# Long convolution, spike-masked attention, then table-chosen attention and feed-forward steps

A Trainium2 kernel in raw Bass, and a series of changes to it. Each change is traced through the code, then its result is given.

The kernel runs a convolution with normalisation, one masked attention over 16 batches, and then a `While` loop on each engine whose steps come from a table in `tab`. In attention the PE writes scores to `bank[b % 4]`, DVE or ACT brings them to a ring of `sh` buffers, Pool shifts them by the row maximum, and the PE turns them into banks 4 and 5 for `Exp` on ACT. `weigh_pe` then multiplies by `v` into the two `YBANKS`, and the DVE divides by the sums. Each engine has its own instruction stream; `s_S`, `s_cp`, `s_nm`, `s_sh`, `s_T` and `s_P` order the attention chain. PSUM tasks are counted by `s_task` when filled and by `s_da` or `s_dd` when drained, with owner strings such as `LATTF` telling which engine drains each task.

## The inputs

The reference program's inputs, by name, type and shape:

~~~text
x: float32 [16, 32, 16, 16]
L0_conv_weight_comp: float32 [32, 169]
L0_conv_kpe: float32 [1, 1, 51, 51]
L1_attn_Wq: float32 [32, 32]
L1_attn_bq: float32 [32]
L1_attn_Wk: float32 [32, 32]
L1_attn_bk: float32 [32]
L1_attn_Wv: float32 [32, 32]
L1_attn_bv: float32 [32]
L1_attn_Wo: float32 [32, 32]
L1_attn_bo: float32 [32]
L1_attn_Ws: float32 [32, 1]
L1_attn_bs: float32 [1]
L1_ffn_ffn_w1: float32 [33, 19, 32, 128]
L1_ffn_ffn_b1: float32 [33, 19, 128]
L1_ffn_ffn_w2: float32 [33, 19, 128, 32]
L1_ffn_ffn_b2: float32 [33, 19, 32]
L1_ffn_wq: float32 [33, 19, 32, 32]
L1_ffn_wk: float32 [33, 19, 32, 32]
L1_ffn_wv: float32 [33, 19, 32, 32]
L1_ffn_wo: float32 [33, 19, 32, 32]
L1_ffn_attn_mask: bool [33, 19]
L1_ffn_ffn_mask: bool [33, 19]
~~~

## The kernel

This version passes the check below. Parts that the changes do not touch are left out, as marked.

~~~python
import numpy as np
import concourse.bass as bass
from concourse import mybir
from contextlib import ExitStack
F32 = mybir.dt.float32
BF16 = mybir.dt.bfloat16
I32 = mybir.dt.int32
U32 = mybir.dt.uint32
U8 = mybir.dt.uint8
U16 = mybir.dt.uint16
ALU = mybir.AluOpType
ACT = mybir.ActivationFunctionType
AX = mybir.AxisListType
P = 128
B, C, HW = 16, 32, 16
S = HW * HW
NH = S // P
NG = B * C // P
GB = B // NG
KS = 51
R = KS // 2
YH = P // HW
NE = 3 * YH
NQ = 9
# ... lines 25 to 27 left out
NCK = C // C8
NB = 2 * HW - 1
NOPS, NSTEPS, HID = 19, 33, 128
SCALE = float(np.float32(1.0 / np.sqrt(C)))
DECAY = float(np.exp(np.float32(-0.1)))
NEG = -1e30
FLOOR = -1e29
NONE = 4 * NSTEPS
CG = C // GB
NV = 8
LIF_ITERS = 10
LIF_BLOCKS = -(-S // LIF_ITERS)
# ... lines 40 to 46 left out
def constants():
# ... lines 48 to 59 left out
    rank = np.tile(NOPS - np.arange(NOPS, dtype=np.float32), (P, 1))
# ... lines 61 to 73 left out
    c["spread"] = np.tile(np.repeat(np.eye(GB, dtype=np.float32), C, axis=1), (NV, 1))
    c["identf"] = ident
    return c
def build(nc, d):
    with ExitStack() as ctx:
        def sb(name, shape, dt=F32):
            return ctx.enter_context(nc.sbuf_tensor(name, shape, dt))
        def sem(name):
            return ctx.enter_context(nc.semaphore(name))
# ... lines 83 to 85 left out
        def part(t, n):
            a = t[:, at[0]:at[0] + n]
            at[0] += n
            return a
# ... lines 90 to 133 left out
        invg = sb("invg", [C, NG, C])
        invs = sb("invs", [C, NG, S])
        hT = sb("hT", [P, NG, S])
        outT = sb("outT", [P, NG, S])
        qT = sb("qT", [P, NG, S])
        v = sb("v", [P, NH, B, C])
        relu = big[:, 0:GB * NG * S].rearrange("p (q g s) -> p q g s", q=GB, g=NG)
        probT = [big[:, (GB * NG + NH * i) * S:(GB * NG + NH * (i + 1)) * S].rearrange("p (h s) -> p h s", h=NH)
                 for i in range(B)]
        NSH = 8
        sh = [sb(f"shifted{i}", [P, NH, S]) for i in range(NSH)]
        nmax = sb("nmax", [P, B, NH])
        sinv = sb("sinv", [P, NG, S])
        yn = sb("yn", [P, NG, S])
        negm = sb("negm", [P, NH, S])
        wl1 = sb("wl1", [P, 2 * C + 5])
        wqr, wkr = wl1[:, 0:C], wl1[:, C:2 * C]
        wsr, bqr, bkr, bsr, bor = (wl1[:, 2 * C + i:2 * C + i + 1] for i in range(5))
        wl2 = sb("wl2", [C, GB * C + C + 1])
# ... lines 153 to 183 left out
        NWA = 2 * GB * C + 2 * C
# ... lines 185 to 190 left out
        tabd = nc.dram_tensor("step_table", [NOPS, NSTEPS + 1], I32)
        psum = ctx.enter_context(nc.psum_tensor("bank", [P, 8 * 512], F32))
# ... lines 193 to 225 left out
        def wait(eng, s, base, k):
            if type(base) is int and base + k <= 0:
                return
            eng.wait_ge(s, base + k)
        RING = 2
        NPAIR = B // 2
        YBANKS = (6, 7)
        NT = NE // 4
        TBANK = [(0, 1, 5, 7, 6)[n % 5] for n in range(3 * NT)] + [(0, 1, 5, 7)[n % 4] for n in range(NT)]
        STATS = 4
        CBANK = (2, 2, 3, 3, 2, 3, 0, 1)
        CDRAIN = "AADDADAD"
        TOKENS = (4, 6)
        WVO = (bank[2], bank[3])
        SPAREB = bank[0]
        WARM = 20
        TOEP = "AADADA" + "ADAADA" + "ADADAD" + "ADADAD"
        CONVT = "DD"
        PRE = "A" + "A" + "AD" + "A" + "AAAA" + "AAAA" + "AAAA" + "D" + "AA"
        ATTY = "DDDD"
        RESY = "DDDD"
        CENTREB = (1, 2, 3, 6)
        VARB = (0, 4, 5, 7)
        LPRE = "AAAA" + "ADAD"
        FF = "ADAD" + "ADAD" + "AAAD"
        K_CONVT = 0
        K_WVO = K_CONVT + len(CONVT)
        K_PRE = K_WVO + 2
        K_CUR = K_PRE + NH
        K_Q = K_CUR + 1
        K_V = K_Q + 2 * NG
        K_CNT = K_V + NG
        K_RES = K_CNT + 1
        K_ATT = K_RES + NH
        STATIC = CONVT + PRE + RESY
        assert K_ATT + NG == len(STATIC)
        LATT = LPRE + ATTY
        SPARE = 7
        LATTF = LPRE + ATTY[:NG - 1] + "AAAA" + ATTY[-1] + "AA" + "ADAD" + "AD"
        K_HF = len(LPRE) + NG - 1
        HBANK = ((0, 1, 2, 3), (6, 5, 7, 4))
        TOKEN0 = bank[4]
        FIRST0 = bank[0]
        ZBANK = (0, 1, 2, 3)
        PBANK = (4, 5)
        FIRSTP = (1, 2)
        def count(who, owners):
            return sum(o == who for o in owners)
        class Tasks:
            def __init__(self, owners, at=0, a=0, d=0, y0=len(LPRE)):
                self.owners, self.at, self.a, self.d, self.y0 = owners, at, a, d, y0
            def bank(self, k):
                return bank[YBANKS[(k - self.y0) % 2] if k >= self.y0 else 8 - RING + k % RING]
            def fill_wait(self, pe, k):
                if k >= RING:
                    who = self.owners[k - RING]
                    n = count(who, self.owners[:k - RING + 1])
                    wait(pe, s_da if who == "A" else s_dd, self.a if who == "A" else self.d, n)
                elif k == 0:
                    wait(pe, s_da, self.a, 0)
                    wait(pe, s_dd, self.d, 0)
            def filled(self, eng, k):
                wait(eng, s_task, self.at, k + 1)
            def drained(self, eng, k):
                wait(eng, s_da, self.a, count("A", self.owners[:k]))
                wait(eng, s_dd, self.d, count("D", self.owners[:k]))
        st = Tasks(STATIC, y0=K_ATT)
        def rep(ap, n):
            p, m = ap.shape
            return ap.unsqueeze(1).broadcast_to([p, n, m])
        def flat(ap):
            names = "abcd"[:len(ap.shape) - 1]
            return ap.rearrange(f"p {' '.join(names)} -> p ({' '.join(names)})")
        def placed(eng, g):
            return eng.tensor_tensor(invs[:, g, :].rearrange("p (k x) -> p k x", k=NV), rep(invg[:, g, :], NV), chosen[:, :, :], ALU.mult)
# ... lines 301 to 313 left out
        def next_step(eng, step, reg_r, reg_op, reg_code):
            r = eng.snap(reg_r) + 1
            eng.wait_ge(s_op, r)
            eng.reg_alu(reg_r, reg_r, 1, ALU.add)
            eng.reg_load(reg_op, opi[0:1, 0:1])
            op = eng.snap(reg_op, min_val=0, max_val=NOPS - 1)
            eng.reg_load(reg_code, tab[0:1, bass.ds(op * (NSTEPS + 1) + (NSTEPS - 1) - step, 1)])
        @block.sync
        def _(sp):
            sp.dma_start(ident, d["identf"]).then_inc(s_id, 16)
            sp.dma_start(flat(wx[:, 0:1, :, :]), d["wx"][:, 0:NQ * HW]).then_inc(s_wx0, 16)
            sp.dma_start(flat(wx[:, 1:, :, :]), d["wx"][:, NQ * HW:]).then_inc(s_wx, 16)
            sp.dma_start(flat(xrev[:, :, :, :]).rearrange("p (h n) -> p h n", h=NH),
                         d["xrev"].rearrange("(h p) n -> p h n", p=P)).then_inc(s_xrev, 16)
            sp.dma_start(constf[:, :], d["constf"]).then_inc(s_cf, 16)
            sp.dma_start(wl1[:, :], d["wl1"]).then_inc(s_wl1, 16)
            sp.dma_start(wl2[:, :], d["wl2"]).then_inc(s_wl2, 16)
            sp.dma_start(flat(xin[:, :, :, :]).rearrange("p (h n) -> p h n", h=NH),
                         d["xtok"].rearrange("(h p) n -> p h n", p=P)).then_inc(s_xin, 16)
            sp.dma_start(masks8[:, :, :], d["masks"]).then_inc(s_tabl, 16)
            sp.dma_start(flat(maskc[:, :, :]), d["maskc"]).then_inc(s_mask, 16)
            sp.dma_start(flat(gather[:, :, :]), d["gather"]).then_inc(s_gather, 16)
            sp.dma_start(flat(chosen[:, :, :]), d["chosen"]).then_inc(s_chosen, 16)
            sp.dma_start(spread[:, :], d["spread"]).then_inc(s_spread, 16)
            sp.wait_ge(s_tabi, 1)
            sp.dma_start(tabd[:, :], tabi[:, :]).then_inc(s_tabmove, 16)
            sp.wait_ge(s_tabmove, 16)
            sp.dma_start(tab[0:1, :], tabd[:, :].rearrange("n m -> (n m)").unsqueeze(0)).then_inc(s_tabmove, 16)
            reg_f = sp.alloc_register("sp_ffn_loads")
            sp.reg_mov(reg_f, 16)
            reg_code, reg_op, reg_step, reg_kind, reg_r = (
                sp.alloc_register("sp_" + n) for n in ("code", "op", "step", "kind", "round"))
            sp.reg_mov(reg_r, 1)
            sp.wait_ge(s_tabmove, 32)
            sp.wait_ge(s_op, 1)
            sp.reg_load(reg_op, opi[0:1, 0:1])
            op = sp.snap(reg_op, min_val=0, max_val=NOPS - 1)
            sp.reg_load(reg_code, tab[0:1, bass.ds(op * (NSTEPS + 1) + NSTEPS, 1)])
            with sp.While(lambda: sp.snap(reg_code) < NONE):
                sp.reg_alu(reg_step, reg_code, 2, ALU.logical_shift_right)
                sp.reg_alu(reg_kind, reg_code, 3, ALU.bitwise_and)
                b = sp.snap(reg_step, min_val=0, max_val=NSTEPS - 1)
                kind = sp.snap(reg_kind)
                op = sp.snap(reg_op, min_val=0, max_val=NOPS - 1)
                n = b * NOPS + op
                r = sp.snap(reg_r)
                sp.dma_start(wa[:, :], d["wa"][bass.ds(n, 1), :, :].rearrange("o p n -> (o p) n")).then_inc(s_wA, 16)
                sp.dma_start(wf[:, :], d["wf"][bass.ds(n, 1), :, :].rearrange("o p n -> (o p) n")).then_inc(s_wF, 16)
                f = sp.snap(reg_f)
                sp.wait_ge(s_wA, r * 16)
                sp.wait_ge(s_wF, f)
                r = sp.snap(reg_r) + 1
                sp.wait_ge(s_op, r)
                sp.reg_alu(reg_r, reg_r, 1, ALU.add)
                sp.reg_alu(reg_f, reg_f, 16, ALU.add)
                sp.reg_load(reg_op, opi[0:1, 0:1])
                op = sp.snap(reg_op, min_val=0, max_val=NOPS - 1)
                sp.reg_load(reg_code, tab[0:1, bass.ds(op * (NSTEPS + 1) + (NSTEPS - 1) - b, 1)])
            for i in range(2):
                sp.wait_ge(s_fin, 2 * i + 1)
                sp.dma_start(d["out"].rearrange("(g p) s -> p g s", p=P)[:, 2 * i:2 * i + 2, :],
                             outT[:, 2 * i:2 * i + 2, :]).then_inc(s_out, 16)
            sp.wait_ge(s_out, 32)
        def attention_pool(pool, masked, between, reg_att=None):
            for b in range(B):
                if masked:
                    pool.wait_ge(s_nm, b + 1)
                else:
                    att = pool.snap(reg_att) + 1
                    pool.wait_ge(s_nm, att)
                    pool.reg_alu(reg_att, reg_att, 1, ALU.add)
                for ih in range(NH):
                    last = nc.gpsimd.tensor_scalar(sh[b % NSH][:, ih, :], sh[b % NSH][:, ih, :], -1.0 if masked else 1.0,
                                                   nmax[:, b, ih:ih + 1], ALU.mult, ALU.add)
                last.then_inc(s_sh, 1)
                between(b)
        @block.gpsimd
        def _(pool):
            nc.gpsimd.memset(ones256[:, :], 1.0 / S).then_inc(s_zero, 1)
            nc.gpsimd.memset(eps[:, :], 1e-5).then_inc(s_zero, 1)
            nc.gpsimd.memset(onesb[:, :], 1.0).then_inc(s_zero, 1)
            nc.gpsimd.memset(dsum[:, :], 0.0).then_inc(s_zero, 1)
            nc.gpsimd.memset(onesq[:, :], 1.0)
            nc.gpsimd.memset(onesc[:, :], 1.0)
            nc.gpsimd.memset(tiny[:, :], 1e-30).then_inc(s_zero, 1)
            for ck in (1, 2, 3):
                filter_rows(ck, pool, nc.gpsimd.tensor_tensor, s_filtP)
            pool.wait_ge(s_id, 16)
            wait(pool, s_da, 0, count("A", STATIC[:K_PRE]))
            pool.wait_ge(s_cf, 16)
            nc.gpsimd.tensor_tensor(bdv[:, :], wvo[:, :], blk, ALU.mult).then_inc(s_bdv, 1)
            for g in range(NG):
                wait(pool, s_da, 0, count("A", STATIC[:K_V + g + 1]))
                for h in range(NH):
                    vg = v[:, h, g * GB:(g + 1) * GB, :]
                    nc.gpsimd.tensor_tensor(vg, vg, rep(bvo[:, :], GB), ALU.add).then_inc(s_vb, 1)
            def residual(g):
                wait(pool, s_dd, 0, count("D", STATIC[:K_ATT + g + 1]))
                wait(pool, s_da, 0, count("A", STATIC[:K_ATT]))
                nc.gpsimd.tensor_tensor(outT[:, g, :], outT[:, g, :], yn[:, g, :], ALU.add).then_inc(s_resP, 1)
            def residuals(b):
                if b >= 12 and (b - 12) % 3 == 0:
                    residual((b - 12) // 3)
# ... lines 417 to 437 left out
            with pool.While(lambda: pool.snap(reg_code) < NONE):
# ... lines 439 to 443 left out
                with pool.If(kind >= 2):
                    def place_weights(b):
                        if b == 10:
                            r = pool.snap(reg_r)
                            pool.wait_ge(s_wF, r * 16)
                            nc.gpsimd.tensor_tensor(loaded[:, :], eps[0:1, :], eps[0:1, :], ALU.add).then_inc(s_seen2, 1)
                            nc.gpsimd.tensor_copy(wfs[:, :], wf[:, :]).then_inc(s_w1z, 1)
                    attention_pool(pool, False, place_weights, reg_att)
                next_step(pool, b, reg_r, reg_op, reg_code)
        def product_pe(pe, t, k, lhsT, rhs, cols):
            t.fill_wait(pe, k)
            pe.matmul(t.bank(k)[:, 0:cols], lhsT, rhs, start=True, stop=True).then_inc(s_task, 1)
# ... lines 456 to 460 left out
        def strip(b):
            q = b % GB
            return b // GB, slice(q * C, (q + 1) * C), (q * C, 0)
        def score_pe(pe, b, h, keys):
            g, rows, at_row = strip(b)
            mm = pe.matmul(bank[b % 4][:, h * S:(h + 1) * S], qT[rows, g, h * P:(h + 1) * P], keys[rows, g, :],
                           start=True, stop=True, tile_position=at_row)
            if h == NH - 1:
                mm.then_inc(s_S, 1)
        def scores_pe(pe, bs, keys):
            for h in range(NH):
                for b in bs:
                    score_pe(pe, b, h, keys)
        def turn_pe(pe, base, b):
            wait(pe, s_sh, base, b + 1)
            if b >= 2:
                wait(pe, s_P, base, b - 1)
            for jh in range(NH):
                for ih in range(NH):
                    mm = pe.transpose(bank[4 + b % 2][:, jh * S + ih * P:jh * S + (ih + 1) * P],
                                      sh[b % NSH][:, ih, jh * P:(jh + 1) * P], ident)
            mm.then_inc(s_T, 1)
        def weigh_pe(pe, base, t, k0, g):
            t.drained(pe, k0 + max(g - 1, 0))
            if t is st and g == 0:
                pe.wait_ge(s_vb, NG * NH)
            wait(pe, s_P, base, GB * (g + 1))
            out = bank[YBANKS[g % 2]]
            for jh in range(NH):
                for q in range(GB):
                    b = g * GB + q
                    pe.matmul(out[q * C:(q + 1) * C, 0:S], v[:, jh, b, :], probT[b][:, jh, :],
                              start=(jh == 0), stop=(jh == NH - 1), tile_position=(0, q * C))
            if t is st:
                pe.matmul(out[:, S:2 * S], onesq[:, :], tiny[:, :], start=True, stop=False)
            for jh in range(NH):
                for q in range(GB):
                    mm = pe.matmul(out[q * C:(q + 1) * C, S:2 * S], onesc[:, :], probT[g * GB + q][:, jh, :],
                                   start=t is not st and jh == 0, stop=(jh == NH - 1), tile_position=(0, q * C))
            mm.then_inc(s_task, 1)
        def attention_pe(pe, base, t, k0, keys, ahead, masked):
            ahead()
            for g in range(NG):
                if g + 1 < NG:
                    wait(pe, s_nm if masked else s_cp, base, GB * (g + 1) - (0 if masked else B))
                    scores_pe(pe, range(GB * (g + 1), GB * (g + 2)), keys)
                for q in range(GB):
                    turn_pe(pe, base, GB * g + q)
                    if q == 1 and g:
                        weigh_pe(pe, base, t, k0, g - 1)
        @block.tensor
        def _(pe):
            def keep_clock(n):
                for h in range(NH + 1):
                    if h:
                        pe.wait_ge(s_lnc, NH * n + h)
                    spare(SPAREB, SPARE)
            def spare(into, n):
                for i in range(n):
                    pe.matmul(into, ident[:, 0:P // 2].bitcast(BF16), constf[:, 0:2 * P].bitcast(BF16), start=True, stop=True)
# ... lines 521 to 523 left out
            def toeplitz(ck):
                for i in range(NT):
# ... lines 526 to 531 left out
                    if TBANK[n] in TBANK[:n]:
                        last = max(m for m in range(n) if TBANK[m] == TBANK[n])
                        pe.wait_ge(s_toepA if TOEP[last] == "A" else s_toepD, count(TOEP[last], TOEP[:last + 1]))
                    for u in range(4):
                        a0 = 4 * i + 3 - u
# ... lines 537 to 638 left out
            def first_token0():
                pe.wait_ge(s_resP, 1)
                pe.wait_ge(s_cen, 1)
                pe.wait_ge(s_nm, B)
                pe.matmul(FIRST0[0:1, C:2 * C], outT[:, 0, 0:1], centre[:, 0:C], start=True, stop=True).then_inc(s_row0, 1)
            attention_pe(pe, 0, st, K_ATT, kt, before_spikes, True)
            first_token0()
            def centred(g):
                if g < 2:
                    pe.wait_ge(s_resP, g + 1)
                else:
                    pe.wait_ge(s_resD, g - 1)
                pe.matmul(bank[CENTREB[g]][:, 0:S], centre[:, :], outT[:, g, :], start=True, stop=True).then_inc(s_rc, 1)
            def variance(g):
                pe.wait_ge(s_rq, g + 1)
                for k in range(NV):
                    mm = pe.matmul(bank[VARB[g]][0:C, 0:C], gather[:, k, :], sqT[:, g, k * C:(k + 1) * C],
                                   start=(k == 0), stop=(k == NV - 1))
                mm.then_inc(s_rv, 1)
            def scale(g):
                if g == NG - 1:
                    pe.wait_ge(s_ri2, 1)
                else:
                    pe.wait_ge(s_ri3, g + 1)
                pe.matmul(bank[VARB[g]][:, S:2 * S], spread[:, :], invs[:, g, :], start=True, stop=True).then_inc(s_rb, 1)
# ... lines 664 to 666 left out
            pe.wait_ge(s_op, 1)
            pe.reg_load(reg_op, opi[0:1, 0:1])
            pe.wait_ge(s_gather, 16)
            pe.wait_ge(s_spread, 16)
            variance(0)
            variance(1)
            op = pe.snap(reg_op, min_val=0, max_val=NOPS - 1)
            pe.reg_load(reg_code, tab[0:1, bass.ds(op * (NSTEPS + 1) + NSTEPS, 1)])
            centred(2)
            variance(2)
            centred(3)
            scale(0)
            scale(1)
            variance(3)
            scale(2)
            spare(bank[1], 4)
            scale(3)
            def weight_products(into=PBANK):
                pe.reg_alu(reg_next, reg_code, 2, ALU.bitwise_and)
                with pe.If(pe.snap(reg_next) != 0):
                    pe.reg_alu(reg_loads, reg_r, 16, ALU.mult)
                    loads = pe.snap(reg_loads)
                    pe.wait_ge(s_wA, loads)
                    for i in range(2):
                        pe.matmul(bank[into[i]][:, 0:P], wa[:, i * GB * C:(i + 1) * GB * C],
                                  rep(wa[:, (2 * GB + i) * C:(2 * GB + i + 1) * C], NG), start=True, stop=True).then_inc(s_wp, 1)
            weight_products(FIRSTP)
            with pe.While(lambda: pe.snap(reg_code) < NONE):
# ... lines 695 to 699 left out
                def count_tasks(owners, attended):
                    if attended:
                        pe.reg_alu(reg_wp, reg_wp, 2, ALU.add)
                        pe.reg_alu(reg_att, reg_att, B, ALU.add)
                    pe.reg_alu(reg_task, reg_task, len(owners), ALU.add)
                    pe.reg_alu(reg_da, reg_da, count("A", owners), ALU.add)
                    pe.reg_alu(reg_dd, reg_dd, count("D", owners), ALU.add)
                def hidden(r, gp):
                    for q in range(GB):
                        rows = slice(q * C, (q + 1) * C)
                        if (gp, q) == (1, GB - 1):
                            pe.wait_ge(s_rowc, r)
                        pe.matmul(bank[HBANK[gp][q]][:, :], w1r[rows, :], flat(hT[rows, 2 * gp:2 * gp + 2, :]),
                                  start=True, stop=True, tile_position=(q * C, 0)).then_inc(s_task, 1)
                def outputs(t, k, ns):
                    for i, n in enumerate(ns):
                        for q in range(GB):
                            mm = pe.matmul(bank[ZBANK[n]][q * C:(q + 1) * C, 0:S], w2s, relu[:, q, n, :],
                                           start=True, stop=True, tile_position=(0, q * C))
                        mm.then_inc(s_task, 1)
                def token0(r):
                    pe.matmul(TOKEN0[:, 0:1], w1r[0:C, :], hT[0:C, 0, 0:1], start=True, stop=True,
                              tile_position=(0, 0)).then_inc(s_h0, 1)
# ... lines 723 to 757 left out
                    def ahead():
                        product_pe(pe, t, 0, bda[:, :], hT[:, 0, :], S)
                        product_pe(pe, t, 1, bda[:, :], hT[:, 1, :], S)
                        t.drained(pe, 1)
                        scores_pe(pe, (0, 1, 2, 3), hT)
                        product_pe(pe, t, 2, bda[:, :], hT[:, 2, :], S)
                        product_pe(pe, t, 3, bda[:, :], hT[:, 3, :], S)
                        for g in range(NG):
                            values(t, NG + g, hT, g, bdv[:, :])
                    attention_pe(pe, att, t, len(LPRE), hT, ahead, False)
                with pe.If(kind == 3):
# ... lines 769 to 771 left out
                    pe.wait_ge(s_w1z, r)
                    wait(pe, s_P, att, B - 1)
                    t.drained(pe, K_HF - 1)
                    token0(r)
                    hidden(r, 0)
                    token0_row()
                    weigh_pe(pe, att, t, len(LPRE), NG - 1)
                    k = K_HF + GB + 1
                    t.drained(pe, k - 1)
                    outputs(t, k, (0, 1))
                    spare(bank[5], 6)
                    t.drained(pe, k)
                    hidden(r, 1)
                    spare(bank[3], 4)
                    next_step(pe, b, reg_r, reg_op, reg_code)
                    t.drained(pe, k + 2 + GB)
                    outputs(t, k + 2 + GB, (2, 3))
                    weight_products()
                    spare(bank[6], 4)
                    count_tasks(LATTF, True)
                with pe.If(kind == 2):
                    b = pe.snap(reg_step, min_val=0, max_val=NSTEPS - 1)
                    att = pe.snap(reg_att)
                    t = Tasks(LATT, pe.snap(reg_task), pe.snap(reg_da), pe.snap(reg_dd))
                    weigh_pe(pe, att, t, len(LPRE), NG - 1)
                    count_tasks(LATT, True)
                    da, dd = pe.snap(reg_da), pe.snap(reg_dd)
                    pe.wait_ge(s_da, da)
# ... lines 800 to 803 left out
        def attention_act(act, base, masked, meanwhile=()):
# ... lines 805 to 809 left out
            def copy_scores(b):
                wait(act, s_S, base, b + 1)
                if b >= NSH:
                    wait(act, s_T, base, b - NSH + 1)
                nc.scalar.activation(flat(sh[b % NSH]), bank[b % 4][:, :], ACT.Copy).then_inc(s_cp, 1)
            if not masked:
                for b in range(4):
                    copy_scores(b)
                    if b < len(meanwhile):
                        meanwhile[b]()
                for m in meanwhile[4:]:
                    m()
            for b in range(B):
                if not masked and b + 4 < B:
                    copy_scores(b + 4)
                wait(act, s_T, base, b + 1)
                nc.scalar.activation(flat(probT[b]), bank[4 + b % 2][:, :], ACT.Exp).then_inc(s_P, 1)
        @block.scalar
        def _(act):
            act.dma_start(flat(kx[:, :, :]), d["kx"]).then_inc(s_kx, 16)
            def ln_act():
                for h in range(NH):
                    act.wait_ge(s_lnc, h + 1)
                    nc.scalar.activation(sq[:, h, :, :], xc[:, h, :, :], ACT.Square).then_inc(s_lns, 1)
                for h in range(NH):
                    hb = slice(h * B, (h + 1) * B)
                    act.wait_ge(s_lnv, h + 1)
                    nc.scalar.activation(dev[:, hb], var[:, hb], ACT.Sqrt, bias=eps[:, :], scale=1.0 / C).then_inc(s_lnd, 1)
            def copy_toep(ck):
                for n in range(ck * NT, (ck + 1) * NT):
# ... lines 840 to 843 left out
            def scale_conv(j):
                act.wait_ge(s_conv, j + 1)
                for cg in (2 * j, 2 * j + 1):
                    if CDRAIN[cg] == "A":
                        nc.scalar.activation(convr[:, cg, :], bank[CBANK[cg]][:, (cg % 2) * S:(cg % 2 + 1) * S], ACT.Copy,
                                             scale=rstd[:, cg:cg + 1]).then_inc(s_convA, 1)
            act.wait_ge(s_zero, 2)
            nc.scalar.activation(table[:, :], eps[0:1, :], ACT.Sqrt)
# ... lines 852 to 854 left out
            for i in range(2):
                cs = slice(i * C // 2, (i + 1) * C // 2)
                nc.scalar.activation(flat(sqc[:, cs, :, :]), flat(xcc[:, cs, :, :]), ACT.Square).then_inc(s_sq, 1)
            act.wait_ge(s_vh, 1)
            nc.scalar.activation(vhalf[:, :], bank[STATS][:, 0:CG], ACT.Copy).then_inc(s_vhs, 1)
# ... lines 860 to 867 left out
            def copy(t, k, dst, src):
                t.filled(act, k)
                nc.scalar.activation(dst, src, ACT.Copy).then_inc(s_da, 1)
# ... lines 871 to 873 left out
            def copy_half(k, h, dst):
                copy(st, k, dst[:, :, h * P:(h + 1) * P], st.bank(k)[:, :].rearrange("p (g s) -> p g s", g=NG))
# ... lines 876 to 904 left out
            def deviation(g):
                act.wait_ge(s_rv, g + 1)
                nc.scalar.activation(devg[:, g, :], bank[VARB[g]][0:C, 0:C], ACT.Sqrt, bias=eps[0:C, :],
                                     scale=1.0 / C).then_inc(s_rd, 1)
            reg_att, reg_task = act.alloc_register("act_att"), act.alloc_register("act_task")
            act.reg_mov(reg_att, B)
# ... lines 911 to 930 left out
            with act.While(lambda: act.snap(reg_code) < NONE):
                act.reg_alu(reg_step, reg_code, 2, ALU.logical_shift_right)
                act.reg_alu(reg_kind, reg_code, 3, ALU.bitwise_and)
                b = act.snap(reg_step, min_val=0, max_val=NSTEPS - 1)
                kind = act.snap(reg_kind)
                r = act.snap(reg_r)
                def token0(r):
                    act.wait_ge(s_w1z, r)
                    ffns = act.snap(reg_ffns)
                    act.wait_ge(s_h0, ffns)
                    nc.scalar.activation(h0[:, :], TOKEN0[:, 0:1], ACT.Relu, bias=b1s).then_inc(s_h0r, 1)
                    act.reg_alu(reg_ffns, reg_ffns, 1, ALU.add)
                def hidden(t, k, gp, strips=(0, 2)):
                    for q in strips:
                        t.filled(act, k + q)
                        nc.scalar.activation(relu[:, q, 2 * gp:2 * gp + 2, :],
                                             bank[HBANK[gp][q]][:, :].rearrange("p (g s) -> p g s", g=2),
                                             ACT.Relu, bias=b1s).then_inc(s_da, 1)
                def outputs(t, k, ns):
                    for i, n in enumerate(ns):
                        t.filled(act, k + i)
                        nc.scalar.activation(hT[:, n, :], bank[ZBANK[n]][:, 0:S], ACT.Identity, bias=b2s).then_inc(s_da, 1)
                with act.If(kind == 1):
# ... lines 954 to 971 left out
                    queries(1)
                    attention_act(act, att, False, (lambda: queries(2), lambda: queries(3),
                                                    lambda: copy_values(t, NG, 0), lambda: copy_values(t, NG + 2, 2)))
                    act.reg_alu(reg_att, reg_att, B, ALU.add)
                with act.If(kind == 3):
                    b = act.snap(reg_step, min_val=0, max_val=NSTEPS - 1)
                    t = Tasks(LATTF, act.snap(reg_task))
                    k = K_HF + GB + 1
                    token0(r)
                    hidden(t, K_HF, 0, range(GB))
                    outputs(t, k, (0, 1))
                    hidden(t, k + 2, 1)
                    outputs(t, k + 2 + GB, (2,))
                    next_step(act, b, reg_r, reg_op, reg_code)
                    act.reg_alu(reg_task, reg_task, len(LATTF), ALU.add)
                with act.If(kind == 2):
                    b = act.snap(reg_step, min_val=0, max_val=NSTEPS - 1)
                    act.reg_alu(reg_task, reg_task, len(LATT), ALU.add)
                    next_step(act, b, reg_r, reg_op, reg_code)
        @block.vector
        def _(dve):
            chain = {"base": 0, "n": 0}
            def link(ins):
                chain["n"] += 1
                ins.then_inc(s_dve, 1)
                dve.wait_ge(s_dve, chain["base"] + chain["n"])
            def copy_toep(ck):
                for n in range(ck * NT, (ck + 1) * NT):
# ... lines 1000 to 1003 left out
            def scale_conv(j):
                dve.wait_ge(s_conv, j + 1)
                for cg in (2 * j, 2 * j + 1):
                    if CDRAIN[cg] == "D":
                        nc.vector.tensor_scalar(convr[:, cg, :], bank[CBANK[cg]][:, (cg % 2) * S:(cg % 2 + 1) * S],
                                                rstd[:, cg:cg + 1], None, ALU.mult).then_inc(s_convD, 1)
            for ck in (0,):
                filter_rows(ck, dve, nc.vector.tensor_tensor, s_filtD)
# ... lines 1012 to 1052 left out
            def pick_op(r):
                dve.wait_ge(s_row, r)
                dve.wait_ge(s_seen, r)
                nc.vector.tensor_copy(row[:, :], TOKEN0[0:1, C:2 * C]).then_inc(s_rowc, 1)
                dve.wait_ge(s_rowc, r)
                argmax_op(row[:, 0:NOPS])
# ... lines 1059 to 1083 left out
            def copy_half(k, h, dst):
                st.filled(dve, k)
                nc.vector.tensor_copy(dst[:, :, h * P:(h + 1) * P],
                                      st.bank(k)[:, :].rearrange("p (g s) -> p g s", g=NG)).then_inc(s_dd, 1)
            def block_diagonal(dst, src, scale):
                return nc.vector.scalar_tensor_tensor(dst[:, :], src, scale, blk, ALU.mult, ALU.mult)
            copy_half(K_PRE + 1, 1, xt)
# ... lines 1091 to 1113 left out
            chain["base"], chain["n"] = dve.snap(reg_c), 0
            nc.vector.tensor_scalar(spk[:, :], mem[:, :], 1.0, None, ALU.is_ge).then_inc(s_spk, 1)
            st.filled(dve, K_CNT)
            nc.vector.tensor_scalar(spm[:, :], st.bank(K_CNT)[:, 0:S], 0.5, NEG, ALU.is_lt, ALU.mult).then_inc(s_dd, 1)
            dve.wait_ge(s_mask, 16)
            wait(dve, s_dd, 0, count("D", STATIC[:K_CNT + 1]))
            nc.vector.tensor_tensor(negm[:, :, :], maskc[:, :, :], rep(spm[:, :], NH), ALU.add).then_inc(s_negm, 1)
            dve.wait_ge(s_negm, 1)
            def row_max(base, b, masked):
                if masked:
                    scores = bank[b % 4]
                    wait(dve, s_S, base, b + 1)
                    if b >= NSH:
                        wait(dve, s_T, base, b - NSH + 1)
                    for ih in range(NH):
                        m = nc.vector.tensor_tensor_reduce(sh[b % NSH][:, ih, :], scores[:, ih * S:(ih + 1) * S],
                                                           negm[:, ih, :], -1.0, -FLOOR, ALU.add, ALU.min, nmax[:, b, ih:ih + 1])
                else:
                    wait(dve, s_cp, base, b + 1 - B)
                    m = nc.vector.tensor_reduce(nmax[:, b, :], sh[b % NSH][:, :, :], AX.X, ALU.max, negate=True)
                m.then_inc(s_nm, 1)
            def normed_output(t, k, g, to):
                t.filled(dve, k)
                link(nc.vector.reciprocal(sinv[:, g, :], bank[YBANKS[g % 2]][:, S:2 * S]))
                return nc.vector.tensor_tensor(to[:, g, :], bank[YBANKS[g % 2]][:, 0:S], sinv[:, g, :], ALU.mult)
            def masked_output(g):
                normed_output(st, K_ATT + g, g, yn).then_inc(s_dd, 1)
                if g >= 2:
                    wait(dve, s_dd, 0, count("D", STATIC[:K_ATT + g + 1]))
                    wait(dve, s_da, 0, count("A", STATIC[:K_ATT]))
                    nc.vector.tensor_tensor(outT[:, g, :], outT[:, g, :], yn[:, g, :], ALU.add).then_inc(s_resD, 1)
            def attention_dve(base, masked, output, early=()):
                for b in range(B):
                    row_max(base, b, masked)
                    if b == 3:
                        for e in early:
                            e()
                    if b % GB == 3 and b >= 2 * GB:
                        output(b // GB - 2)
            def inverted(g):
                dve.wait_ge(s_rd, g + 1)
                nc.vector.reciprocal(invg[:, g, :], devg[:, g, :]).then_inc(s_ri1, 1)
                if g == NG - 1:
                    dve.wait_ge(s_ri1, g + 1)
                    placed(nc.vector, g).then_inc(s_ri2, 1)
            def normed(g):
                dve.wait_ge(s_rb, g + 1)
                nc.vector.tensor_tensor(hT[:, g, :], bank[VARB[g]][:, S:2 * S], hT[:, g, :],
                                        ALU.mult).then_inc(s_hlo if g < 2 else s_hhi, 1)
            attention_dve(0, True, masked_output)
            dve.wait_ge(s_chosen, 16)
# ... lines 1165 to 1167 left out
            masked_output(2)
            for g in range(2):
                dve.wait_ge(s_rq, g + 1)
                nc.vector.tensor_copy(hT[:, g, :], bank[CENTREB[g]][:, 0:S])
            reg_code, reg_op, reg_step, reg_kind, reg_r = (
                dve.alloc_register("dve_" + n) for n in ("code", "op", "step", "kind", "round"))
            dve.wait_ge(s_tabmove, 32)
            dve.wait_ge(s_op, 1)
            dve.reg_load(reg_op, opi[0:1, 0:1])
            masked_output(3)
            inverted(0)
            inverted(1)
            inverted(2)
            op = dve.snap(reg_op, min_val=0, max_val=NOPS - 1)
            dve.reg_load(reg_code, tab[0:1, bass.ds(op * (NSTEPS + 1) + NSTEPS, 1)])
            normed(0)
            normed(1)
            inverted(3)
            normed(2)
            normed(3)
            reg_att, reg_task, reg_da, reg_dd = (dve.alloc_register(n) for n in ("dve_att", "dve_task", "dve_da", "dve_dd"))
            dve.reg_alu(reg_c, reg_c, chain["n"], ALU.add)
# ... lines 1190 to 1208 left out
            def weight_diagonals(of=PBANK):
                dve.reg_alu(reg_next, reg_code, 2, ALU.bitwise_and)
                with dve.If(dve.snap(reg_next) != 0):
                    wp = dve.snap(reg_wp)
                    for i, (diagonal, scale) in enumerate(((bda, SCALE), (bdv, 1.0))):
                        dve.wait_ge(s_wp, wp + (i + 1))
                        block_diagonal(diagonal, bank[of[i]][:, 0:P], scale).then_inc(s_bd2, 1)
                    dve.reg_alu(reg_wp, reg_wp, 2, ALU.add)
            weight_diagonals(FIRSTP)
# ... lines 1218 to 1225 left out
            with dve.While(lambda: dve.snap(reg_code) < NONE):
# ... lines 1227 to 1231 left out
                def count_tasks(owners, attended):
                    dve.reg_alu(reg_c, reg_c, chain["n"], ALU.add)
                    if attended:
                        dve.reg_alu(reg_att, reg_att, B, ALU.add)
                    dve.reg_alu(reg_task, reg_task, len(owners), ALU.add)
                    dve.reg_alu(reg_da, reg_da, count("A", owners), ALU.add)
                    dve.reg_alu(reg_dd, reg_dd, count("D", owners), ALU.add)
                def hidden(t, k, gp):
                    for q in (1, 3):
                        t.filled(dve, k + q)
                        nc.vector.tensor_scalar(relu[:, q, 2 * gp:2 * gp + 2, :],
                                                bank[HBANK[gp][q]][:, :].rearrange("p (g s) -> p g s", g=2), b1s, 0.0,
                                                ALU.add, ALU.max).then_inc(s_dd, 1)
# ... lines 1245 to 1274 left out
                with dve.If(kind >= 2):
                    att = dve.snap(reg_att)
                    chain["base"], chain["n"] = dve.snap(reg_c), 0
                    t = Tasks(LATT, dve.snap(reg_task))
                    def output(g):
                        normed_output(t, len(LPRE) + g, g, hT).then_inc(s_dd, 1)
                    def copy_values(g):
                        t.filled(dve, NG + g)
                        nc.vector.tensor_copy(v[:, :, g * GB:(g + 1) * GB, :].rearrange("p h b c -> p h (b c)"),
                                              t.bank(NG + g)[:, 0:S].rearrange("p (h n) -> p h n", h=NH)).then_inc(s_dd, 1)
                    attention_dve(att, False, output, (lambda: copy_values(1), lambda: copy_values(3)))
                    output(2)
                    dve.reg_alu(reg_c, reg_c, chain["n"], ALU.add)
                with dve.If(kind == 3):
                    b = dve.snap(reg_step, min_val=0, max_val=NSTEPS - 1)
                    chain["base"], chain["n"] = dve.snap(reg_c), 0
                    t = Tasks(LATTF, dve.snap(reg_task), dve.snap(reg_da), dve.snap(reg_dd))
                    pick_op(r)
                    normed_output(t, K_HF + GB, NG - 1, hT).then_inc(s_dd, 1)
                    k = K_HF + GB + 1
                    hidden(t, k + 2, 1)
                    next_step(dve, b, reg_r, reg_op, reg_code)
                    finish(t, k + 2 + GB)
                    count_tasks(LATTF, True)
                    dve.reg_alu(reg_ffa, reg_da, 0, ALU.add)
                    dve.reg_alu(reg_ffd, reg_dd, 0, ALU.add)
                    weight_diagonals()
                    place_next()
                with dve.If(kind == 2):
                    b = dve.snap(reg_step, min_val=0, max_val=NSTEPS - 1)
                    chain["base"], chain["n"] = dve.snap(reg_c), 0
                    t = Tasks(LATT, dve.snap(reg_task))
                    normed_output(t, len(LPRE) + NG - 1, NG - 1, hT).then_inc(s_dd, 1)
                    pick_op(r)
                    count_tasks(LATT, True)
# ... lines 1310 to 1316 left out
def kernel(**inputs):
# ... lines 1318 to 1324 left out
    def swapped(a):
        return _np.swapaxes(a, -1, -2)
    def tok(a):
        return a.reshape(B, C, S).transpose(2, 0, 1).reshape(S, B * C)
    def down(a):
        return _np.tile(a.reshape(1, -1), (P, 1))
    def reps(a):
        return _np.tile(a.reshape(C, -1), (GB, 1))
# ... lines 1333 to 1339 left out
    arrays = {
# ... lines 1341 to 1345 left out
        "wl2": _np.concatenate([_np.tile(at["Wv"].T, (1, GB)), at["Wo"], at["bv"].reshape(C, 1)], axis=1),
        "wa": _np.concatenate([_np.tile(swapped(ff["wq"]), (1, 1, GB)), _np.tile(swapped(ff["wv"]), (1, 1, GB)),
                               swapped(ff["wk"]), ff["wo"]], axis=2),
        "wf": _np.concatenate([ff["ffn_w2"], ff["ffn_b1"][:, :, None], _np.tile(ff["ffn_b2"], (1, GB))[:, :, None],
                               _np.tile(ff["ffn_w1"], (1, GB, 1))], axis=2),
# ... lines 1351 to 1355 left out
    for name, a in arrays.items():
        a = arrays[name] = _np.ascontiguousarray(a)
        d[name] = nc.dram_tensor(name + "_dram", a.shape, _mybir.dt.from_np(a.dtype), kind="ExternalInput").ap()
    d["out"] = nc.dram_tensor("out_dram", (B * C, S), _mybir.dt.float32, kind="ExternalOutput").ap()
# ... lines 1360 to 1363 left out
~~~

## The check

Each version is built for the chip and then run in the instruction-level simulator with its race detector on. The run must end, and the outputs must be finite and agree with the reference within bounds. A version can fail by a data race (a PSUM bank conflict among them), a semaphore race, a deadlock, NaN or inf, wrong values, a read of memory that it has not written, or a refusal by the build. The simulator fills memory that was never written with NaN and refuses most reads of bytes that still belong to an earlier tile.

## Change 1, to the kernel above

~~~diff
--- before.py
+++ after.py
@@ -481,7 +481,7 @@
                                       sh[b % NSH][:, ih, jh * P:(jh + 1) * P], ident)
             mm.then_inc(s_T, 1)
         def weigh_pe(pe, base, t, k0, g):
-            t.drained(pe, k0 + max(g - 1, 0))
+            t.drained(pe, k0 + g)
             if t is st and g == 0:
                 pe.wait_ge(s_vb, NG * NH)
             wait(pe, s_P, base, GB * (g + 1))
~~~

The change makes `weigh_pe` wait for the drain of every task before `k0 + g`, where it waited for those before `k0 + max(g - 1, 0)`. Two things are to be checked: whether the DVE reaches `output(g - 1)` without needing anything the PE issues after `weigh_pe` of group `g`, and whether `s_da` and `s_dd` reach the counts awaited for group `NG - 1` under `STATIC`, `LATT` and `LATTF`.

`attention_pe` issues `weigh_pe` of groups 0, 1 and 2 behind turns 5, 9 and 13. The DVE runs `output(0)` after row 11 and `output(1)` after row 15. Scores 8 to 11 are issued ahead of turn 4 and scores 12 to 15 ahead of turn 8, and with `NSH` 8 masked rows 11 and 15 need turns 3 and 7. Unmasked, ACT copies rows 11 and 15 after `Exp` of rows 6 and 10, whose turns precede the weighings of groups 1 and 2. So `output(g - 1)` needs nothing issued behind the weighing of group `g`. `output(2)` and `masked_output(2)` stand on the DVE ahead of every read of group 3.

For group 3 the wait covers `STATIC[:25]`, which holds 18 A and 7 D, or the first 11 tasks of `LATT` and `LATTF`, which hold 6 A and 5 D. The A counts equal those already awaited for group 0. The D counts add three `normed_output` drains, each with its own `s_dd` increment, to the 4 or 2 D tasks before them. Both counts are reached.

Verdict: it passes the check.

Result: the version passed the check.

## Change 2, to the kernel above

This one passes the check and is taken as given; some later changes start from it.

~~~diff
--- before.py
+++ after.py
@@ -140,7 +140,7 @@
         relu = big[:, 0:GB * NG * S].rearrange("p (q g s) -> p q g s", q=GB, g=NG)
         probT = [big[:, (GB * NG + NH * i) * S:(GB * NG + NH * (i + 1)) * S].rearrange("p (h s) -> p h s", h=NH)
                  for i in range(B)]
-        NSH = 8
+        NSH = 6
         sh = [sb(f"shifted{i}", [P, NH, S]) for i in range(NSH)]
         nmax = sb("nmax", [P, B, NH])
         sinv = sb("sinv", [P, NG, S])
@@ -261,7 +261,7 @@
         assert K_ATT + NG == len(STATIC)
         LATT = LPRE + ATTY
         SPARE = 7
-        LATTF = LPRE + ATTY[:NG - 1] + "AAAA" + ATTY[-1] + "AA" + "ADAD" + "AD"
+        LATTF = LPRE + ATTY[:NG - 1] + "ADAD" + ATTY[-1] + "AA" + "ADAD" + "AD"
         K_HF = len(LPRE) + NG - 1
         HBANK = ((0, 1, 2, 3), (6, 5, 7, 4))
         TOKEN0 = bank[4]
@@ -383,8 +383,8 @@
                     pool.wait_ge(s_nm, att)
                     pool.reg_alu(reg_att, reg_att, 1, ALU.add)
                 for ih in range(NH):
-                    last = nc.gpsimd.tensor_scalar(sh[b % NSH][:, ih, :], sh[b % NSH][:, ih, :], -1.0 if masked else 1.0,
-                                                   nmax[:, b, ih:ih + 1], ALU.mult, ALU.add)
+                    last = nc.gpsimd.tensor_scalar(sh[b % NSH][:, ih, :], sh[b % NSH][:, ih, :], nmax[:, b, ih:ih + 1], 1.0,
+                                                   ALU.subtract if masked else ALU.add, ALU.mult)
                 last.then_inc(s_sh, 1)
                 between(b)
         @block.gpsimd
@@ -673,12 +673,12 @@
             op = pe.snap(reg_op, min_val=0, max_val=NOPS - 1)
             pe.reg_load(reg_code, tab[0:1, bass.ds(op * (NSTEPS + 1) + NSTEPS, 1)])
             centred(2)
+            scale(0)
+            scale(1)
             variance(2)
             centred(3)
-            scale(0)
-            scale(1)
+            scale(2)
             variance(3)
-            scale(2)
             spare(bank[1], 4)
             scale(3)
             def weight_products(into=PBANK):
@@ -779,15 +779,12 @@
                     k = K_HF + GB + 1
                     t.drained(pe, k - 1)
                     outputs(t, k, (0, 1))
-                    spare(bank[5], 6)
                     t.drained(pe, k)
                     hidden(r, 1)
-                    spare(bank[3], 4)
                     next_step(pe, b, reg_r, reg_op, reg_code)
                     t.drained(pe, k + 2 + GB)
                     outputs(t, k + 2 + GB, (2, 3))
                     weight_products()
-                    spare(bank[6], 4)
                     count_tasks(LATTF, True)
                 with pe.If(kind == 2):
                     b = pe.snap(reg_step, min_val=0, max_val=NSTEPS - 1)
@@ -823,7 +820,7 @@
                 if not masked and b + 4 < B:
                     copy_scores(b + 4)
                 wait(act, s_T, base, b + 1)
-                nc.scalar.activation(flat(probT[b]), bank[4 + b % 2][:, :], ACT.Exp).then_inc(s_P, 1)
+                nc.scalar.activation(flat(probT[b]), bank[4 + b % 2][:, :], ACT.Exp, scale=-1.0 if masked else 1.0).then_inc(s_P, 1)
         @block.scalar
         def _(act):
             act.dma_start(flat(kx[:, :, :]), d["kx"]).then_inc(s_kx, 16)
@@ -940,8 +937,8 @@
                     act.wait_ge(s_h0, ffns)
                     nc.scalar.activation(h0[:, :], TOKEN0[:, 0:1], ACT.Relu, bias=b1s).then_inc(s_h0r, 1)
                     act.reg_alu(reg_ffns, reg_ffns, 1, ALU.add)
-                def hidden(t, k, gp, strips=(0, 2)):
-                    for q in strips:
+                def hidden(t, k, gp):
+                    for q in (0, 2):
                         t.filled(act, k + q)
                         nc.scalar.activation(relu[:, q, 2 * gp:2 * gp + 2, :],
                                              bank[HBANK[gp][q]][:, :].rearrange("p (g s) -> p g s", g=2),
@@ -978,7 +975,7 @@
                     t = Tasks(LATTF, act.snap(reg_task))
                     k = K_HF + GB + 1
                     token0(r)
-                    hidden(t, K_HF, 0, range(GB))
+                    hidden(t, K_HF, 0)
                     outputs(t, k, (0, 1))
                     hidden(t, k + 2, 1)
                     outputs(t, k + 2 + GB, (2,))
@@ -1148,8 +1145,8 @@
                     if b == 3:
                         for e in early:
                             e()
-                    if b % GB == 3 and b >= 2 * GB:
-                        output(b // GB - 2)
+                    if b in (10, 14):
+                        output((b - 10) // GB)
             def inverted(g):
                 dve.wait_ge(s_rd, g + 1)
                 nc.vector.reciprocal(invg[:, g, :], devg[:, g, :]).then_inc(s_ri1, 1)
@@ -1174,9 +1171,9 @@
             dve.wait_ge(s_tabmove, 32)
             dve.wait_ge(s_op, 1)
             dve.reg_load(reg_op, opi[0:1, 0:1])
-            masked_output(3)
             inverted(0)
             inverted(1)
+            masked_output(3)
             inverted(2)
             op = dve.snap(reg_op, min_val=0, max_val=NOPS - 1)
             dve.reg_load(reg_code, tab[0:1, bass.ds(op * (NSTEPS + 1) + NSTEPS, 1)])
@@ -1289,6 +1286,7 @@
                     b = dve.snap(reg_step, min_val=0, max_val=NSTEPS - 1)
                     chain["base"], chain["n"] = dve.snap(reg_c), 0
                     t = Tasks(LATTF, dve.snap(reg_task), dve.snap(reg_da), dve.snap(reg_dd))
+                    hidden(t, K_HF, 0)
                     pick_op(r)
                     normed_output(t, K_HF + GB, NG - 1, hT).then_inc(s_dd, 1)
                     k = K_HF + GB + 1
~~~

## Change 3, on top of change 2

~~~diff
--- before.py
+++ after.py
@@ -500,14 +500,14 @@
             mm.then_inc(s_task, 1)
         def attention_pe(pe, base, t, k0, keys, ahead, masked):
             ahead()
-            for g in range(NG):
-                if g + 1 < NG:
-                    wait(pe, s_nm if masked else s_cp, base, GB * (g + 1) - (0 if masked else B))
-                    scores_pe(pe, range(GB * (g + 1), GB * (g + 2)), keys)
-                for q in range(GB):
-                    turn_pe(pe, base, GB * g + q)
-                    if q == 1 and g:
-                        weigh_pe(pe, base, t, k0, g - 1)
+            for n in range(B // 2):
+                if n + 2 < B // 2:
+                    wait(pe, s_nm if masked else s_cp, base, 2 * n + 2 - (0 if masked else B))
+                    scores_pe(pe, (2 * n + 4, 2 * n + 5), keys)
+                turn_pe(pe, base, 2 * n)
+                if n % 2 == 0 and n:
+                    weigh_pe(pe, base, t, k0, n // 2 - 1)
+                turn_pe(pe, base, 2 * n + 1)
         @block.tensor
         def _(pe):
             def keep_clock(n):
~~~

The change makes `attention_pe` issue scores in pairs rather than groups of four, and places `weigh_pe` after the first turn of each later group. Two things are to be checked: whether the `s_nm` or `s_cp` count awaited covers the last reader of each `bank[b % 4]` being rewritten, and whether the `s_P` and drain waits of `weigh_pe` depend only on scores and turns already issued.

Trip `n` writes scores `2 * n + 4` and `2 * n + 5` to the banks that held rows `2 * n` and `2 * n + 1`. Masked, the reader of those banks is `row_max` on the DVE, and `s_nm` at `2 * n + 2` covers both rows. Unmasked, the reader is `copy_scores` on ACT, and `s_cp` at `base + 2 * n + 2 - B` covers both copies. The last such wait, for 12 at trip 5, needs row 11, whose scores left at trip 3; masked, row 11 also follows `output(0)` on the DVE, which needs the weighing at trip 2. Each bank has been read before it is rewritten.

`weigh_pe` of group `g` is issued at trip `2 * g + 2`, behind turn `4 * g + 4`. It awaits `s_P` at `4 * g + 4`, so turns up to `4 * g + 3`, all issued. Unmasked, that last `Exp` follows the copy of row `4 * g + 7`, whose scores left at trip `2 * g + 1`. Of the drains, groups 0 and 1 await only those before `k0`. Group 2, at trip 6, awaits `output(0)`, which follows row 10, scored at trip 3, and the weighing at trip 2. Nothing awaited is issued later.

Verdict: it passes the check.

Result: the version passed the check.

## Change 4, on top of change 2

~~~diff
--- before.py
+++ after.py
@@ -383,8 +383,8 @@
                     pool.wait_ge(s_nm, att)
                     pool.reg_alu(reg_att, reg_att, 1, ALU.add)
                 for ih in range(NH):
-                    last = nc.gpsimd.tensor_scalar(sh[b % NSH][:, ih, :], sh[b % NSH][:, ih, :], nmax[:, b, ih:ih + 1], 1.0,
-                                                   ALU.subtract if masked else ALU.add, ALU.mult)
+                    last = nc.gpsimd.tensor_scalar(sh[b % NSH][:, ih, :], sh[b % NSH][:, ih, :], -1.0 if masked else 1.0,
+                                                   nmax[:, b, ih:ih + 1], ALU.mult, ALU.add)
                 last.then_inc(s_sh, 1)
                 between(b)
         @block.gpsimd
@@ -673,12 +673,12 @@
             op = pe.snap(reg_op, min_val=0, max_val=NOPS - 1)
             pe.reg_load(reg_code, tab[0:1, bass.ds(op * (NSTEPS + 1) + NSTEPS, 1)])
             centred(2)
+            variance(2)
+            centred(3)
             scale(0)
             scale(1)
-            variance(2)
-            centred(3)
+            variance(3)
             scale(2)
-            variance(3)
             spare(bank[1], 4)
             scale(3)
             def weight_products(into=PBANK):
@@ -779,12 +779,15 @@
                     k = K_HF + GB + 1
                     t.drained(pe, k - 1)
                     outputs(t, k, (0, 1))
+                    spare(bank[5], 6)
                     t.drained(pe, k)
                     hidden(r, 1)
+                    spare(bank[3], 4)
                     next_step(pe, b, reg_r, reg_op, reg_code)
                     t.drained(pe, k + 2 + GB)
                     outputs(t, k + 2 + GB, (2, 3))
                     weight_products()
+                    spare(bank[6], 4)
                     count_tasks(LATTF, True)
                 with pe.If(kind == 2):
                     b = pe.snap(reg_step, min_val=0, max_val=NSTEPS - 1)
@@ -820,7 +823,7 @@
                 if not masked and b + 4 < B:
                     copy_scores(b + 4)
                 wait(act, s_T, base, b + 1)
-                nc.scalar.activation(flat(probT[b]), bank[4 + b % 2][:, :], ACT.Exp, scale=-1.0 if masked else 1.0).then_inc(s_P, 1)
+                nc.scalar.activation(flat(probT[b]), bank[4 + b % 2][:, :], ACT.Exp).then_inc(s_P, 1)
         @block.scalar
         def _(act):
             act.dma_start(flat(kx[:, :, :]), d["kx"]).then_inc(s_kx, 16)
~~~

The change restores the earlier pool and `Exp` sign arithmetic, the earlier PE order of `scale` and `variance`, and three `spare` calls, keeping the rest. Two things are to be checked: whether `spare` writes `bank[5]`, `bank[3]` and `bank[6]` only after ACT and DVE have finished reading them, and whether the PE order of `centred`, `variance` and `scale` forms no cycle with the DVE order of `inverted` and `masked_output(3)`.

The last attention reader of bank 5 is `Exp` of row 15; `weigh_pe` of group 3 awaits all 16 counts of `s_P` ahead of `spare(bank[5], 6)`. Bank 3 is `HBANK[0][3]`, read by the DVE as task 14, and `t.drained(pe, k - 1)` awaits 8 A and 7 D, which cover it. Bank 6 is `HBANK[1][0]`, read by ACT as task 18, and `t.drained(pe, k + 2 + GB)` covers tasks up to 21. Each `spare` follows its wait on the PE.

`variance(0)` and `variance(1)`, which `inverted(0)` and `inverted(1)` need, precede `centred(2)`. `centred(2)` awaits `s_resD` 1 from `masked_output(2)`, earlier on the DVE. `masked_output(3)` then raises `s_resD` to 2 for `centred(3)`. `inverted(2)` needs `variance(2)`, issued before `centred(3)`. `normed(0)` and `normed(1)` need `scale(0)` and `scale(1)`, issued ahead of `variance(3)`, and `inverted(3)` needs `variance(3)`, ahead of `scale(3)`. The order has no circle.

Pool again forms `nmax` minus `sh` in masked mode, and plain `Exp` takes that sign.

Verdict: it passes the check.

Result: the version passed the check.

## Change 5, to the kernel above

~~~diff
--- before.py
+++ after.py
@@ -500,14 +500,14 @@
             mm.then_inc(s_task, 1)
         def attention_pe(pe, base, t, k0, keys, ahead, masked):
             ahead()
-            for g in range(NG):
-                if g + 1 < NG:
-                    wait(pe, s_nm if masked else s_cp, base, GB * (g + 1) - (0 if masked else B))
-                    scores_pe(pe, range(GB * (g + 1), GB * (g + 2)), keys)
-                for q in range(GB):
-                    turn_pe(pe, base, GB * g + q)
-                    if q == 1 and g:
-                        weigh_pe(pe, base, t, k0, g - 1)
+            for n in range(B // 2):
+                if n + 2 < B // 2:
+                    wait(pe, s_nm if masked else s_cp, base, 2 * n + 2 - (0 if masked else B))
+                    scores_pe(pe, (2 * n + 4, 2 * n + 5), keys)
+                turn_pe(pe, base, 2 * n)
+                if n % 2 == 0 and n:
+                    weigh_pe(pe, base, t, k0, n // 2 - 1)
+                turn_pe(pe, base, 2 * n + 1)
         @block.tensor
         def _(pe):
             def keep_clock(n):
@@ -673,12 +673,12 @@
             op = pe.snap(reg_op, min_val=0, max_val=NOPS - 1)
             pe.reg_load(reg_code, tab[0:1, bass.ds(op * (NSTEPS + 1) + NSTEPS, 1)])
             centred(2)
+            scale(0)
+            scale(1)
             variance(2)
             centred(3)
-            scale(0)
-            scale(1)
+            scale(2)
             variance(3)
-            scale(2)
             spare(bank[1], 4)
             scale(3)
             def weight_products(into=PBANK):
@@ -1174,9 +1174,9 @@
             dve.wait_ge(s_tabmove, 32)
             dve.wait_ge(s_op, 1)
             dve.reg_load(reg_op, opi[0:1, 0:1])
-            masked_output(3)
             inverted(0)
             inverted(1)
+            masked_output(3)
             inverted(2)
             op = dve.snap(reg_op, min_val=0, max_val=NOPS - 1)
             dve.reg_load(reg_code, tab[0:1, bass.ds(op * (NSTEPS + 1) + NSTEPS, 1)])
~~~

The change issues attention scores in pairs, moves `weigh_pe` one turn earlier, issues `scale` earlier on the PE, and puts `masked_output(3)` behind `inverted(1)` on the DVE. Two things are to be checked: whether each `bank[b % 4]` has been read, by the `s_nm` or `s_cp` count awaited, before new scores overwrite it, and whether the `s_ri3` and `s_resD` waits on the PE form no cycle with the DVE order.

Scores `2 * n + 4` and `2 * n + 5` reuse the banks of rows `2 * n` and `2 * n + 1`. Their readers raise `s_nm` in masked mode and `s_cp` in unmasked mode, and the awaited count `2 * n + 2`, less `B` on top of `base` for `s_cp`, covers exactly both. `weigh_pe` of groups 0, 1 and 2 is issued behind turns 4, 8 and 12 and awaits `s_P` 4, 8 and 12, whose turns are issued; unmasked, the last `Exp` of each count follows the copy of row 7, 11 or 15, scored at trip 1, 3 or 5. Group 2 also awaits `output(0)`, run after row 11; its scores left at trip 3 and the weighing of group 0 at trip 2, both before trip 6.

`scale(0)` and `scale(1)` use `invs`, which `placed` forms from the `invg` of `inverted(0)` and `inverted(1)`; these need `variance(0)` and `variance(1)`, issued before `centred(2)`. `masked_output(3)` comes next on the DVE and raises `s_resD` to 2 for `centred(3)`. `inverted(2)` needs `variance(2)`, ahead of `scale(2)`. `normed(0)` and `normed(1)` need scales already issued, and `inverted(3)` needs `variance(3)`, ahead of `scale(3)`. Every wait points to earlier work.

Verdict: it passes the check.

Result: the version passed the check.
